# A change to a kernel

A Trainium2 kernel in Tile for eight cores. Each change is traced through the code before it is run; then its result is given, and at the end why.

## The inputs

From the reference program:

~~~python
kernel_name = 'mk_seq_preln_d2_jaxref_r4_504046'
~~~

The reference program's inputs, by name, type and shape, before any split over the cores:

~~~text
L0_attn_y_all: bfloat16 [4, 2048, 256]
L0_attn_Wq: bfloat16 [64, 256]
L0_attn_bq: bfloat16 [64]
L0_attn_Wk: bfloat16 [64, 256]
L0_attn_bk: bfloat16 [64]
L0_attn_Wv: bfloat16 [64, 256]
L0_attn_bv: bfloat16 [64]
L0_attn_Wo: bfloat16 [256, 64]
L0_attn_bo: bfloat16 [256]
L0_ffn_weight: bfloat16 [256, 256]
L0_ffn_bias: bfloat16 [256]
L1_attn_W_Q: bfloat16 [256, 256]
L1_attn_W_K: bfloat16 [256, 256]
L1_attn_W_V: bfloat16 [256, 256]
L1_attn_W_O: bfloat16 [256, 256]
L1_ffn_W_r: bfloat16 [256, 256]
L1_ffn_W_k: bfloat16 [256, 256]
L1_ffn_W_v: bfloat16 [256, 256]
L1_ffn_mu_r: bfloat16 [256]
L1_ffn_mu_k: bfloat16 [256]
~~~

## The kernel

This version passes the check below. Parts that the changes do not touch are left out, as marked.

~~~python
import heapq
from contextlib import ExitStack
import ml_dtypes
import numpy as np
from concourse import bass, mybir
from concourse.libnrt import ArmIdentity, get_dma_mask_from_physical
BF = mybir.dt.bfloat16
F32 = mybir.dt.float32
ALU = mybir.AluOpType
AF = mybir.ActivationFunctionType
AX = mybir.AxisListType
TS = [256] * 8
NCH = len(TS)
BASE = [sum(TS[:i]) for i in range(NCH)]
KBS = [(c, o) for c in range(NCH) for o in range(TS[c] // 128)]
FAST = 4
BIG = 76.0
LSTAG = [0, 7000, 7000, 8000, 9000, 9000, 10000, 10000]
def run(streams):
    done, started, heap, seq = {}, {}, [], 0
    pend = dict(streams)
    while pend or heap:
        for nm in list(pend):
            fn, deps, dt = pend[nm]
            if all((d[2:] in started) if d.startswith("s:") else (d in done) for d in deps):
                t0 = max([0] + [started[d[2:]] if d.startswith("s:") else done[d] for d in deps]) + dt
                started[nm] = t0
                heapq.heappush(heap, (t0, seq, nm, fn()))
                seq += 1
                del pend[nm]
        t, _, nm, g = heapq.heappop(heap)
        try:
            dt = next(g)
            heapq.heappush(heap, (t + dt, seq, nm, g))
            seq += 1
        except StopIteration:
            done[nm] = t
def input_shard_spec():
    return {
        "L0_attn_y_all": (("core_a", "core_b"), None, None),
        "L1_attn_W_Q": ("hbm", None),
        "L1_attn_W_K": ("hbm", None),
        "L1_attn_W_V": ("hbm", None),
    }
def _tables():
# ... lines 46 to 49 left out
    for L in sorted(set(TS)):
# ... lines 51 to 62 left out
    t["negtri"] = np.tile(np.where(p[None, :] <= p[:, None], 0.0, -1e30), (1, 4)).astype(bf)
# ... lines 64 to 66 left out
    t["cos"] = np.tile(np.cos(ang).astype(np.float32).T, (8, 1)).astype(bf)
    t["sin"] = np.tile(np.sin(ang).astype(np.float32).T, (8, 1)).astype(bf)
# ... lines 69 to 87 left out
def kernel(tc, ins, outs):
    nc = tc.nc
    dve, act, pool, pe, sp = nc.vector, nc.scalar, nc.gpsimd, nc.tensor, nc.sync
    EP = mybir.EngineType.Pool
    ES = mybir.EngineType.SP
# ... lines 93 to 102 left out
    with ExitStack() as es:
        cp = es.enter_context(tc.sbuf_pool(name="const", bufs=1))
        wp = es.enter_context(tc.sbuf_pool(name="work", bufs=2))
        w1 = es.enter_context(tc.sbuf_pool(name="work1", bufs=2))
        wf_ = es.enter_context(tc.sbuf_pool(name="workf", bufs=8))
        wb_ = es.enter_context(tc.sbuf_pool(name="workb", bufs=16))
        pw = es.enter_context(tc.sbuf_pool(name="pexp", bufs=4))
        dp = es.enter_context(tc.tile_pool(name="dram", bufs=1, space=bass.MemoryType.DRAM))
        psS = es.enter_context(tc.psum_pool(name="psS", bufs=2))
        psA = es.enter_context(tc.psum_pool(name="psA", bufs=1))
        psM = es.enter_context(tc.psum_pool(name="psM", bufs=3))
        def ct(shape, dt, name):
            return cp.tile(shape, dt, name=name)
        def mm():
            return psM.tile([128, 512], F32, name="mm")
        def mmb():
            return psM.tile([128, 1024], BF, name="mmb", tag="mm")
        def tf(n, name):
            return wf_.tile([128, 512], F32, name=name, tag="f")[:, 0:n]
        def tb(n, name):
            return wb_.tile([128, 512], BF, name=name, tag="b")[:, 0:n]
        h_sp = sp.partition_id() % 2
        y = a0["y_all"]
        xin = [ct([128, TS[c] // 128, 256], BF, f"xin{c}") for c in range(NCH)]
        def load_x(c):
            o = TS[c] // 2
            nb = o // 128
            sp.dma_start(out=xin[c][:, 0:nb, :],
                         in_=y[0, bass.ds(h_sp * o + BASE[c], o), :].rearrange("(i p) d -> p i d", p=128))
            sp.dma_start(out=xin[c][:, nb:2 * nb, :],
                         in_=y[0, bass.ds(h_sp * (-o) + (BASE[c] + o), o), :].rearrange("(i p) d -> p i d", p=128))
        def ldw(name, shape, src, e, dt=BF):
            t_ = ct(shape, dt, "raw_" + name)
            e.dma_start(out=t_[:], in_=src)
            return t_
        def wfull(w):
            return w[:, :].rearrange("(i p) d -> p i d", p=128)
# ... lines 140 to 158 left out
        MQ = ct([128, 256], BF, "MQ")
        MK = {}
        for L in sorted(set(TS)):
            MK[L] = ct([128, L // 128, L // 2], BF, f"MK{L}")
        def load_mk(L):
            sp.dma_start(out=MK[L][:], in_=tabs[f"mk{L}"][bass.ds(h_sp, 1), :, :, :].rearrange("o p j q -> p (o j) q"))
# ... lines 165 to 176 left out
        KZ = [ct([128, 8, TS[c]], BF, f"KZ{c}") for c in range(NCH)]
# ... lines 178 to 199 left out
        VA = [ct([128, TS[c] // 128, 8, 17], BF, f"VA{c}") for c in range(NCH)]
        QG0 = [ct([68, TS[c]], BF, f"QG0_{c}") for c in range(NCH)]
        QG1 = [ct([128, TS[c]], BF, f"QG1_{c}") for c in range(NCH)]
        XT = [ct([128, 2, 2, TS[c] // 2], BF, f"XT{c}") for c in range(NCH)]
        XH = [ct([128, 256], F32, f"XH{c}") for c in range(NCH)]
        X2 = [ct([128, TS[c] // 256, 256], F32, f"X2_{c}") for c in range(NCH)]
        CT = [ct([128, TS[c] + 1], BF, f"CT{c}") for c in range(NCH)]
        RC = [ct([128, 2, max(TS[c] // 2 + 1, 129)], BF, f"RC{c}") for c in range(NCH)]
        SBG = [c >= NCH - 2 for c in range(NCH)]
        GB = [ct([128, 8, TS[c]], BF, f"GB{c}") if SBG[c] else dp.tile([8, 128, TS[c]], BF, name=f"GB{c}") for c in range(NCH)]
# ... lines 210 to 226 left out
        def init_chunk(e, c):
            e.memset(KT0[c][64:65, :], 1.0)
            e.memset(V0[c][:, :, 64:65], 1.0)
            e.memset(VA[c][:, :, :, 16:17], 1.0)
            e.memset(QG1[c][0:64, :], 0.0)
# ... lines 232 to 238 left out
        def tr(outap, inap):
            n = inap.shape[0]
            pe.transpose(outap, inap, ident[0:n, 0:n])
        K20 = float(2 ** 20 + 1)
        MAG = float(1.5 * 2 ** 14)
# ... lines 244 to 246 left out
        def prep_l0():
            act.copy(bk0[:], bk0b[:])
            act.copy(bq0[:], bq0b[:])
            act.activation(bq8[:], bq0b[:], AF.Copy, scale=0.125)
            ps = mmb()
            for k in range(2):
                tr(ps[:, k * 128:(k + 1) * 128], wkq[:, k * 128:(k + 1) * 128])
            for k in range(2):
# ... lines 255 to 259 left out
            act.copy(Wo0[0:64, 0:256], ps[0:64, 512:768])
        def prep_l0b():
            act.copy(bvp[:, 64:65], bv0b[:])
            ps = mm()
            pe.matmul(ps[0:65, 0:256], bvp[:], Wo0[0:64, 0:256], start=True, stop=True)
            dve.tensor_tensor(Wo0[64:65, 0:256], ps[64:65, 0:256], bo0b[64:65, :], ALU.add)
            src = f0w[:].rearrange("p i d -> p (i d)")
            q0 = tf(512, "q0")
            q1 = tf(512, "q1")
            q2 = tf(512, "q2")
            fo = tb(512, "fo")
            act.activation(q0, src, AF.Copy, scale=K20)
            dve.tensor_tensor(q1, q0, src, ALU.subtract)
            dve.tensor_tensor(q2, q0, q1, ALU.subtract)
            dve.tensor_scalar(fo, q2, MAG, MAG, ALU.add, ALU.subtract)
            ps = mmb()
            for k in range(2):
                for i in range(2):
                    tr(ps[:, k * 256 + i * 128:k * 256 + (i + 1) * 128], fo[:, i * 256 + k * 128:i * 256 + (k + 1) * 128])
            dve.tensor_scalar(Wf0[:].rearrange("p k d -> p (k d)"), ps[:, 0:512], 448.0, -448.0, ALU.min, ALU.max)
        W1 = {}
        def prep_qkv():
            for nm, raw, sc in (("k", w1k, 1.0), ("q", w1q, 0.25), ("v", w1v, 1.0)):
                ps = mmb()
                for k in range(2):
                    tr(ps[:, k * 128:(k + 1) * 128], raw[:, k * 128:(k + 1) * 128])
                W = ct([128, 2, 128], BF, "W1" + nm)
                act.activation(W[:].rearrange("p k d -> p (k d)"), ps[:, 0:256], AF.Copy, scale=sc)
                W1[nm] = W
                if nm != "v":
                    R = ct([128, 2, 128], BF, "W1r" + nm)
                    s4 = ps[:, 0:256].rearrange("p (kh t d) -> p kh t d", t=2, d=8)
                    d4 = R[:].rearrange("p k (h t d) -> p (k h) t d", t=2, d=8)
                    act.activation(d4[:, :, 0, :], s4[:, :, 1, :], AF.Copy, scale=-sc)
                    act.activation(d4[:, :, 1, :], s4[:, :, 0, :], AF.Copy, scale=sc)
                    W1[nm + "r"] = R
        def tr_full(raw):
            ps = mmb()
            for k in range(2):
                for i in range(2):
                    tr(ps[:, k * 256 + i * 128:k * 256 + (i + 1) * 128], raw[:, i, k * 128:(k + 1) * 128])
            return ps
        WF = {}
        mu = ct([128, 2, 2], F32, "mu")
        omu = ct([128, 2, 2], F32, "omu")
        def prep_f():
# ... lines 306 to 308 left out
            WOT = ct([128, 2, 256], BF, "WOT")
            dve.tensor_copy(WOT[:].rearrange("p k d -> p (k d)"), ps[:, 0:512])
            WF["o"] = WOT
            for nm, raw, mi in (("r", wr, 0), ("k", wk, 1)):
                ps = tr_full(raw)
                A = ct([128, 2, 256], BF, "WA" + nm)
                B = ct([128, 2, 256], BF, "WB" + nm)
# ... lines 316 to 323 left out
        def LN(src, n, tag, engs, odt=BF):
            st = wp.tile([128, n, 6], F32, name=f"st_{tag}{n}")
            mv = wp.tile([128, n, 2], F32, name=f"mv_{tag}{n}")
            rs = wp.tile([128, n], F32, name=f"rs_{tag}{n}")
            o = wf_.tile([128, 512], F32, name="ln_" + tag, tag="f") if odt == F32 else w1.tile([128, n * 256], BF, name=f"ln_{tag}{n}")
            o = o[:, 0:n * 256].rearrange("p (i d) -> p i d", d=256)
            for i in range(n):
                dve.bn_stats(st[:, i, :], src[:, i, :])
                dve.bn_aggr(mv[:, i, :], st[:, i, :])
            pool.tensor_scalar(rs[:], mv[:, :, 1], 1e-5, None, ALU.add)
            pool.tensor_tensor(rs[:], rs[:], nhalf[:, 0:n], ALU.pow)
            if "g" in engs or "a" in engs:
                nb = wp.tile([128, n], F32, name=f"nb_{tag}{n}")
                dve.scalar_tensor_tensor(nb[:], mv[:, :, 0], -1.0, rs[:], ALU.mult, ALU.mult)
            for i in range(n):
                if engs[i] == "v":
                    dve.tensor_scalar(o[:, i, :], src[:, i, :], mv[:, i, 0:1], rs[:, i:i + 1], ALU.subtract, ALU.mult)
                elif engs[i] == "g":
                    pool.tensor_scalar(o[:, i, :], src[:, i, :], rs[:, i:i + 1], nb[:, i:i + 1], ALU.mult, ALU.add)
                else:
                    act.activation(o[:, i, :], src[:, i, :], AF.Identity, bias=nb[:, i:i + 1], scale=rs[:, i:i + 1])
            return o
        def transp(src, n, ps):
            for i in range(n):
                for k in range(2):
                    tr(ps[:, (k * n + i) * 128:(k * n + i + 1) * 128], src[:, i, k * 128:(k + 1) * 128])
        def emit_main(coll):
            semi = [0]
            def newsem():
                semi[0] += 1
                return coll.sems[semi[0] - 1]
            def rank_of(arm):
                return arm.logical % 8
            def target(arm, r):
                return inv[arm.logical - arm.logical % 8 + r]
            def send(arm, dst_rank, dst_ap, src_ap, sem):
                pa = target(arm, dst_rank)
                mask = get_dma_mask_from_physical(arm.pa.phys, pa.phys)
                coll.remote_dma(dst_ap, src_ap, remote_sem=sem, pid=pa.pnc, routing_id=pa.rid, dma_engine_mask=mask)
                return bin(mask).count("1")
            xhs = [newsem() for _ in range(NCH)]
            def L0(c):
                T = TS[c]
                O = T // 2
# ... lines 368 to 370 left out
                x = xin[c]
                xn = LN(x, nb, "a", "va" if fast else "vv")
                yield 2500 if nb == 2 else 4000
                ps = mmb()
                transp(xn, nb, ps)
                xT = w1.tile([128, 2, T], BF, name=f"xT0_{T}")
                dve.tensor_copy(xT[:].rearrange("p k t -> p (k t)"), ps[:, 0:2 * T])
                yield 1000
                pk = mm()
                for k in range(2):
                    pe.matmul(pk[0:64, 0:T], Wkq[:, k, 0:64], xT[:, k, :], start=k == 0, stop=k == 1)
                if fast:
                    act.activation(KT0[c][0:64, :], pk[0:64, 0:T], AF.Identity, bias=bk0[:])
                else:
                    dve.tensor_scalar(KT0[c][0:64, :], pk[0:64, 0:T], bk0[:], None, ALU.add)
                pq = mm()
                for k in range(2):
                    pe.matmul(pq[0:64, 0:O], Wkq[:, k, 64:128], xT[:, k, 0:O], start=k == 0, stop=k == 1)
                if fast:
                    act.activation(QT0[c][0:64, :], pq[0:64, 0:O], AF.Identity, bias=bq8[:], scale=0.125)
                else:
                    dve.tensor_scalar(QT0[c][0:64, :], pq[0:64, 0:O], bq0[:], 0.125, ALU.add, ALU.mult)
                pv = mm()
                for i in range(nb):
                    for k in range(2):
                        pe.matmul(pv[:, i * 64:(i + 1) * 64], xT[:, k, i * 128:(i + 1) * 128], Wv0[:, k, :],
# ... lines 397 to 402 left out
                yield 1500 if nb == 2 else 2200
                sq = w1.tile([64, 768], BF, name="sq0")
                pool.tensor_tensor(sq[:, 0:T], KT0[c][0:64, :], KT0[c][0:64, :], ALU.mult)
                pn = mm()
                pe.matmul(pn[0:65, 0:T], sel0[0:64, :], sq[:, 0:T], start=True, stop=True)
                kl = wp.tile([65, 1], F32, name="kl0")
                if c == 0:
                    dve.reduce_max(km0[c][64:65, :], pn[64:65, 0:T], AX.X)
                    exact0(c, 0)
                else:
                    dve.reduce_max(kl[64:65, :], pn[64:65, 0:T], AX.X)
                    dve.tensor_tensor(km0[c][64:65, :], kl[64:65, :], km0[c - 1][64:65, :], ALU.max)
                    kb_ = wp.tile([65, 1], F32, name="kb0")
                    dve.tensor_scalar(kb_[64:65, :], km0[c][64:65, :], -1.0 / 16, BIG, ALU.mult, ALU.add)
                    pool.tensor_tensor(sq[:, 512:512 + O], QT0[c][0:64, :], QT0[c][0:64, :], ALU.mult)
                    pn2 = mm()
                    pe.matmul(pn2[0:65, 0:O], sel0[0:64, :], sq[:, 512:512 + O], start=True, stop=True)
                    dve.tensor_scalar(QT0[c][64:65, :], pn2[64:65, 0:O], -4.0, kb_[64:65, :], ALU.mult, ALU.add)
                yield 2000
                kbs = [kb for kb in KBS if kb[0] <= c]
                per = 512 // O
                av = mm()
                for g0 in range(0, len(kbs), per):
                    grp = kbs[g0:g0 + per]
                    S = mm()
                    for s, (cc, j) in enumerate(grp):
                        st = s == 0
                        if cc == c:
                            pe.matmul(S[:, s * O:(s + 1) * O], ident[:], MK[T][:, j, :], start=st, stop=False, skip_group_check=True)
                            st = False
                        pe.matmul(S[:, s * O:(s + 1) * O], KT0[cc][:, j * 128:(j + 1) * 128], QT0[c][:], start=st, stop=True,
                                  skip_group_check=True)
                    P = tb(512, "P0")
                    act.activation(P[:, 0:len(grp) * O], S[:, 0:len(grp) * O], AF.Exp)
                    for s, (cc, j) in enumerate(grp):
                        pe.matmul(av[0:65, 0:O], V0[cc][:, j, :], P[:, s * O:(s + 1) * O],
                                  start=(g0 + s == 0), stop=(g0 + s == len(kbs) - 1))
                    yield 900 if g0 + per < len(kbs) else 1700
                cx = wp.tile([65, 256], BF, name="cx0")
# ... lines 442 to 444 left out
                    dve.tensor_copy(cx[:, 0:O], av[0:65, 0:O])
                x1 = w1.tile([128, no, 256], F32, name=f"x1_{no}")
                for i in range(no):
                    po = mm()
                    pe.matmul(po[:, 0:257], cx[:, i * 128:(i + 1) * 128], Wo0[:], start=True, stop=True)
                    rc_ = wp.tile([128, 1], F32, name="rc0")
                    dve.reciprocal(rc_[:], po[:, 256:257])
# ... lines 452 to 454 left out
                xf = LN(x1, no, "b", ("a" if fast else "v") * no, F32).rearrange("p i d -> p (i d)")
                W = no * 256
                yield 2500
                qd, qe, xq = tf(W, "qd"), tf(W, "qe"), tb(W, "xq")
                dve.scalar_tensor_tensor(qd, xf, K20, xf, ALU.mult, ALU.subtract)
                dve.scalar_tensor_tensor(qe, xf, K20, qd, ALU.mult, ALU.subtract)
                dve.tensor_scalar(xq, qe, MAG, MAG, ALU.add, ALU.subtract)
                yield 1300 if no == 1 else 2000
                ps = mmb()
                transp(xq.rearrange("p (i d) -> p i d", d=256), no, ps)
                xqT = tb(2 * O, "xqT")
                dve.tensor_scalar(xqT, ps[:, 0:2 * O], 448.0, -448.0, ALU.min, ALU.max)
                yield 900
                pf = mm()
                for i in range(no):
                    for k in range(2):
                        pe.matmul(pf[:, i * 256:(i + 1) * 256], xqT[:, k * O + i * 128:k * O + (i + 1) * 128], Wf0[:, k, :],
# ... lines 472 to 474 left out
                yield 1000
                xn2 = LN(X2[c], no, "c", ("a" if fast else "v") * no)
                yield 2300
                ps = mmb()
                transp(xn2, no, ps)
                xs = tb(2 * O, "xs")
                if fast:
                    act.copy(xs, ps[:, 0:2 * O])
                else:
# ... lines 484 to 498 left out
                        coll.wait_inc(xhs[c], 16, acquire=[XH[c][0:1, :]], expected_ns=1500)
                yield 2200
            def exact0(c, t):
                pe_ = mm()
                pe.matmul(pe_[:, 0:256], ident[:], MQ[:], start=True, stop=False)
                pe.matmul(pe_[:, 0:256], QT0[c][0:64, 0:128], KT0[c][0:64, :], start=False, stop=True)
                m0_ = wp.tile([128, 1], F32, name="m0_")
                dve.tensor_reduce(mn0[:, 64:65], pe_[:, 0:256], AX.X, ALU.max, negate=True)
                pm_ = mm()
                pe.matmul(pm_[0:65, 0:128], mn0[:], ident[:], start=True, stop=True)
                dve.tensor_copy(QT0[c][64:65, 0:128], pm_[64:65, 0:128])
            def P1(c):
                T = TS[c]
                xt = XT[c]
                psl = slice(BASE[c], BASE[c] + T)
                nb = T // 128
                fast = c < FAST
                def proj(w):
                    ps = mm()
                    for k in range(2):
                        pe.matmul(ps[:, 0:T], W1[w][:, k, :], xt[:, :, k, :], start=k == 0, stop=k == 1)
                    return ps[:, 0:T]
                def rope(a, b):
                    t1, t2 = tb(T, "t1"), tb(T, "t2")
                    dve.tensor_tensor(t1, proj(a), cosT[:, psl], ALU.mult)
                    dve.tensor_tensor(t2, proj(b), sinT[:, psl], ALU.mult)
                    return t1, t2
                t1, t2 = rope("k", "kr")
                kr = tb(T, "krot")
                dve.tensor_tensor(kr, t1, t2, ALU.add)
                yield 1500
                for j in range(4):
# ... lines 531 to 540 left out
                dve.tensor_tensor(QG0[c][0:64, :], t1[0:64, :], t2[0:64, :], ALU.add)
                dve.tensor_tensor(QG1[c][64:128, :], t1[64:128, :], t2[64:128, :], ALU.add)
                yield 1500
                pv = mm()
                for i in range(nb):
                    sl, bi = (i * 128) // (T // 2), (i * 128) % (T // 2)
                    for k in range(2):
# ... lines 548 to 552 left out
                else:
                    dve.tensor_copy(VA[c][:, :, :, 0:16], vsrc)
                yield 700
                ksq, qsq = tb(T, "ksq"), tb(T, "qsq")
                pool.tensor_tensor(ksq, kr, kr, ALU.mult)
                pk = mm()
                pe.matmul(pk[0:68, 0:T], sel1[:], ksq, start=True, stop=True)
                yield 600
                if c == 0:
# ... lines 562 to 567 left out
                kl = wp.tile([68, 1], F32, name="kl1")
                dve.reduce_max(kl[:], pk[0:68, 0:T], AX.X)
                dve.tensor_tensor(km1[c][:], kl[:], km1[c - 1][:], ALU.max)
                kb_ = wp.tile([68, 1], F32, name="kb1")
                dve.tensor_scalar(kb_[:], km1[c][:], -1.0 / 8, BIG, ALU.mult, ALU.add)
                pool.tensor_tensor(qsq[0:64, :], QG0[c][0:64, :], QG0[c][0:64, :], ALU.mult)
                pool.tensor_tensor(qsq[64:128, :], QG1[c][64:128, :], QG1[c][64:128, :], ALU.mult)
                pq = mm()
                pe.matmul(pq[0:68, 0:T], sel1[:], qsq, start=True, stop=True)
                if fast:
                    act.activation(QG0[c][64:68, :], pq[64:68, 0:T], AF.Identity, bias=kb_[64:68, :], scale=-2.0)
# ... lines 579 to 582 left out
            def exact1(c, t):
                last = BASE[c] // 128 + t
                mx = None
                for kb in range(last + 1):
                    kc, ki = KBS[kb]
                    ko = ki * 128
                    S = psS.tile([128, 1024], F32, name="S")
                    for g in range(2):
# ... lines 591 to 593 left out
                        Q = QG0[c] if g == 0 else QG1[c]
# ... lines 595 to 598 left out
                    mb = wp.tile([128, 8], F32, name="mx")
# ... lines 600 to 602 left out
                    else:
                        m2 = wp.tile([128, 8], F32, name="mx2")
                        dve.tensor_tensor(m2[:], mx[:], mb[:], ALU.max)
                        mx = m2
                dve.tensor_scalar(mxn[:, 64:68], mx[:, 0:4], -1.0, None, ALU.mult)
                dve.tensor_scalar(mxn[:, 0:4], mx[:, 4:8], -1.0, None, ALU.mult)
                pm = mm()
                pe.matmul(pm[0:68, 0:128], mxn[:], ident[:], start=True, stop=True)
                dve.tensor_copy(QG0[c][64:68, t * 128:(t + 1) * 128], pm[64:68, 0:128])
                dve.tensor_copy(QG1[c][0:4, t * 128:(t + 1) * 128], pm[0:4, 0:128])
            def A1(c):
                T = TS[c]
                nqb = T // 128
                b0 = BASE[c] // 128
                cb = w1.tile([128, nqb, 128], BF, name=f"cb{nqb}")
# ... lines 618 to 620 left out
                def unit(av, kb, h0, ob, first):
# ... lines 622 to 627 left out
                    Q = QG0[c] if g == 0 else QG1[c]
                    S = psS.tile([128, 1024], F32, name="S")
# ... lines 630 to 636 left out
                    P = pw.tile([128, 1024], BF, name="P", tag="P")
                    P3 = P[:].rearrange("p (i q) -> p i q", i=hp)
                    act.activation(P3[:, :, 0:w], S[:].rearrange("p (i q) -> p i q", i=hp)[:, :, 0:w], AF.Exp)
                    for i in range(hp):
                        for qb in range(off // 128, nqb):
                            o = ob(h0 + i, qb)
                            pe.matmul(av[:, o:o + 17], P3[:, i, qb * 128 - off:(qb + 1) * 128 - off], VA[kc][:, ki, h0 + i, :],
                                      start=(first and i == 0 and qb == 0),
                                      stop=(kb == nkb - 1), skip_group_check=True)
                def finish(av, s):
                    a4 = av[:].rearrange("p (b d) -> p b d", d=17)
                    dve.tensor_copy(SUM1[:, c, s, :], a4[:, :, 16])
                    rc_ = wp.tile([128, 16], F32, name="rc1")
                    dve.reciprocal(rc_[:], SUM1[:, c, s, :])
                    H = 4 if T == 512 else 8
                    dst = cb[:].rearrange("p q (g h d) -> p g q h d", h=H, d=16)[:, s if T == 512 else 0]
                    dve.tensor_tensor(dst, a4[:, :, 0:16].rearrange("p (q h) d -> p q h d", h=H),
                                      rc_[:].rearrange("p (q h o) -> p q h o", h=H, o=1).broadcast_to([128, 16 // H, H, 16]), ALU.mult)
                if T == 512:
                    for g in range(2):
                        av = psA.tile([128, 272], F32, name="av")
# ... lines 658 to 662 left out
                else:
                    av = psA.tile([128, 272], F32, name="av")
# ... lines 665 to 667 left out
                            yield 930
                    finish(av, 0)
                    dve.tensor_copy(SUM1[:, c, 1, :], SUM1[:, c, 0, :])
                ps = mmb()
                for qb in range(nqb):
                    tr(ps[:, qb * 128:(qb + 1) * 128], cb[:, qb, :])
                if c > 0:
# ... lines 675 to 677 left out
                O = T // 2
# ... lines 679 to 686 left out
            def F(c):
                T = TS[c]
                O = T // 2
                no = O // 128
                n3 = no + 1
                W = no * 256
                x3 = w1.tile([128, n3, 256], F32, name=f"x3_{n3}")
                po = mm()
                for i in range(no):
                    for s in range(2):
                        pe.matmul(po[:, i * 256:(i + 1) * 256], RC[c][:, s, 1 + i * 128:1 + (i + 1) * 128], WF["o"][:, s, :],
                                  start=(i == 0 and s == 0), stop=s == 1, skip_group_check=True)
                ph = mm()
                for s in range(2):
                    pe.matmul(ph[:, 0:256], RC[c][:, s, 0:128], WF["o"][:, s, :], start=s == 0, stop=s == 1)
                dve.tensor_tensor(x3[:, 0:no, :].rearrange("p i d -> p (i d)"), po[:, 0:W], X2[c][:].rearrange("p i d -> p (i d)"), ALU.add)
                dve.tensor_tensor(x3[:, no, :], ph[:, 0:256], XH[c][:], ALU.add)
                yield 1200
                xn = LN(x3, n3, "d", "v" * n3)
                yield 3300
                ps = mmb()
                transp(xn, n3, ps)
                xt = wp.tile([128, 2, O + 1], BF, name=f"xt3_{O}")
                p4 = ps[:, 0:2 * n3 * 128].rearrange("p (k t) -> p k t", k=2)
                dve.tensor_copy(xt[:, :, 1:O + 1], p4[:, :, 0:O])
                dve.tensor_copy(xt[:, :, 0:1], p4[:, :, O:O + 1])
                yield 1200
                pk = mm()
                for fb in range(2):
                    n = 0
                    for A, o in (("kA", 1), ("kB", 0)):
                        for k in range(2):
                            pe.matmul(pk[:, fb * O:(fb + 1) * O], WF[A][:, k, fb * 128:(fb + 1) * 128], xt[:, k, o:o + O],
                                      start=(fb == 0 and n == 0), stop=n == 3, skip_group_check=True)
                            n += 1
                rk, k2 = tb(2 * O, "rk"), tb(2 * O, "k2")
                dve.tensor_scalar(rk, pk[:, 0:2 * O], 0.0, None, ALU.max)
                dve.tensor_tensor(k2, rk, rk, ALU.mult)
                yield 1600
                pr = mm()
                for i in range(no):
                    n = 0
                    for A, o in (("rA", 1), ("rB", 0)):
                        for k in range(2):
                            pe.matmul(pr[:, i * 256:(i + 1) * 256], xt[:, k, o + i * 128:o + (i + 1) * 128], WF[A][:, k, :],
                                      start=(i == 0 and n == 0), stop=n == 3, skip_group_check=True)
                            n += 1
                th, u, ot = tf(W, "th"), tf(W, "u"), tb(W, "ot")
                act.activation(th, pr[:, 0:W], AF.Tanh, scale=0.5)
                yield 1000
                pv = mm()
                for i in range(no):
                    for fb in range(2):
                        pe.matmul(pv[:, i * 256:(i + 1) * 256], k2[:, fb * O + i * 128:fb * O + (i + 1) * 128], WF["v"][:, fb, :],
                                  start=(i == 0 and fb == 0), stop=fb == 1, skip_group_check=True)
                dve.scalar_tensor_tensor(u, th, 1.0, pv[:, 0:W], ALU.add, ALU.mult)
                dve.tensor_tensor(ot, u, x3[:, 0:no, :].rearrange("p i d -> p (i d)"), ALU.add)
                yield 1500
                sem = newsem()
                for arm in tc.SwitchCoreId([EP, ES], n=128):
# ... lines 747 to 762 left out
            def once(fn):
                fn()
                yield 100
            def init_rest():
                for c in range(1, NCH):
                    init_chunk(dve, c)
            run(dict(
# ... lines 770 to 772 left out
                + [(f"L{c}", (lambda c=c: L0(c), [f"s:L{c - 1}"] if c else ["W0"], LSTAG[c])) for c in range(NCH)]
                + [(f"P{c}", (lambda c=c: P1(c), [f"L{c}", "W1"], 0)) for c in range(NCH)]
                + [(f"A{c}", (lambda c=c: A1(c), [f"P{c}"] + ([f"A{c - 1}"] if c else []), 300)) for c in range(NCH)]
                + [(f"F{c}", (lambda c=c: F(c), [f"A{c}", "WF"], 2500)) for c in range(NCH)]))
        shared = [t_[:] for t_ in XT + XH + RC + GB]
        with tc.collective(replica_groups=[list(range(8))], sems=4 * NCH, shared_outs=shared) as coll:
            emit_main(coll)
~~~

## The check

Each version is built for the chip and then run in the instruction-level simulator with its race detector on. The run must end, and the outputs must be finite and agree with the reference within bounds. A version can fail by a data race, a semaphore race, a deadlock, NaN or inf, wrong values, a read of memory that it has not written, or a refusal by the build. The simulator fills memory that was never written with NaN and refuses most reads of bytes that still belong to an earlier tile. Tile gives a tile its slot at its first write; tiles of one tag take their slots in the order in which the code first writes them, while other ready work may be reordered; a deadlock over slots is found when the kernel is built.

## Change 1, to the kernel above

~~~diff
--- before.py
+++ after.py
@@ -15,7 +15,8 @@
 KBS = [(c, o) for c in range(NCH) for o in range(TS[c] // 128)]
 FAST = 4
 BIG = 76.0
-LSTAG = [0, 7000, 7000, 8000, 9000, 9000, 10000, 10000]
+LSTAG = [0, 8000, 8000, 8000, 8000, 8000, 8000, 8000]
+FDEF = [4, 5, 5, 6, 6, 6, 7, 7]
 def run(streams):
     done, started, heap, seq = {}, {}, [], 0
     pend = dict(streams)
@@ -104,23 +105,34 @@
         cp = es.enter_context(tc.sbuf_pool(name="const", bufs=1))
         wp = es.enter_context(tc.sbuf_pool(name="work", bufs=2))
         w1 = es.enter_context(tc.sbuf_pool(name="work1", bufs=2))
-        wf_ = es.enter_context(tc.sbuf_pool(name="workf", bufs=8))
-        wb_ = es.enter_context(tc.sbuf_pool(name="workb", bufs=16))
         pw = es.enter_context(tc.sbuf_pool(name="pexp", bufs=4))
         dp = es.enter_context(tc.tile_pool(name="dram", bufs=1, space=bass.MemoryType.DRAM))
         psS = es.enter_context(tc.psum_pool(name="psS", bufs=2))
         psA = es.enter_context(tc.psum_pool(name="psA", bufs=1))
-        psM = es.enter_context(tc.psum_pool(name="psM", bufs=3))
+        psL = es.enter_context(tc.psum_pool(name="psL", bufs=2))
+        psP = es.enter_context(tc.psum_pool(name="psP", bufs=1))
         def ct(shape, dt, name):
             return cp.tile(shape, dt, name=name)
-        def mm():
-            return psM.tile([128, 512], F32, name="mm")
-        def mmb():
-            return psM.tile([128, 1024], BF, name="mmb", tag="mm")
-        def tf(n, name):
-            return wf_.tile([128, 512], F32, name=name, tag="f")[:, 0:n]
-        def tb(n, name):
-            return wb_.tile([128, 512], BF, name=name, tag="b")[:, 0:n]
+        def psum(stream):
+            pl = psL if stream == "L" else psP
+            def mm():
+                return pl.tile([128, 512], F32, name="mm" + stream, tag="mm")
+            def mmb():
+                return pl.tile([128, 1024], BF, name="mmb" + stream, tag="mm")
+            return mm, mmb
+        def scratch(stream, nf, nb_):
+            pf = es.enter_context(tc.sbuf_pool(name="f" + stream, bufs=nf))
+            pb = es.enter_context(tc.sbuf_pool(name="b" + stream, bufs=nb_))
+            def tf(n, name):
+                return pf.tile([128, 512], F32, name=name + stream, tag="f")[:, 0:n]
+            def tb(n, name):
+                return pb.tile([128, 512], BF, name=name + stream, tag="b")[:, 0:n]
+            return tf, tb
+        mmL, mmbL = psum("L")
+        mmP, mmbP = psum("P")
+        tfL, tbL = scratch("L", 4, 6)
+        tfP, tbP = scratch("P", 1, 8)
+        tfF, tbF = scratch("F", 2, 4)
         h_sp = sp.partition_id() % 2
         y = a0["y_all"]
         xin = [ct([128, TS[c] // 128, 256], BF, f"xin{c}") for c in range(NCH)]
@@ -248,7 +260,7 @@
             act.copy(bk0[:], bk0b[:])
             act.copy(bq0[:], bq0b[:])
             act.activation(bq8[:], bq0b[:], AF.Copy, scale=0.125)
-            ps = mmb()
+            ps = mmbL()
             for k in range(2):
                 tr(ps[:, k * 128:(k + 1) * 128], wkq[:, k * 128:(k + 1) * 128])
             for k in range(2):
@@ -260,19 +272,19 @@
             act.copy(Wo0[0:64, 0:256], ps[0:64, 512:768])
         def prep_l0b():
             act.copy(bvp[:, 64:65], bv0b[:])
-            ps = mm()
+            ps = mmL()
             pe.matmul(ps[0:65, 0:256], bvp[:], Wo0[0:64, 0:256], start=True, stop=True)
             dve.tensor_tensor(Wo0[64:65, 0:256], ps[64:65, 0:256], bo0b[64:65, :], ALU.add)
             src = f0w[:].rearrange("p i d -> p (i d)")
-            q0 = tf(512, "q0")
-            q1 = tf(512, "q1")
-            q2 = tf(512, "q2")
-            fo = tb(512, "fo")
+            q0 = tfL(512, "q0")
+            q1 = tfL(512, "q1")
+            q2 = tfL(512, "q2")
+            fo = tbL(512, "fo")
             act.activation(q0, src, AF.Copy, scale=K20)
             dve.tensor_tensor(q1, q0, src, ALU.subtract)
             dve.tensor_tensor(q2, q0, q1, ALU.subtract)
             dve.tensor_scalar(fo, q2, MAG, MAG, ALU.add, ALU.subtract)
-            ps = mmb()
+            ps = mmbL()
             for k in range(2):
                 for i in range(2):
                     tr(ps[:, k * 256 + i * 128:k * 256 + (i + 1) * 128], fo[:, i * 256 + k * 128:i * 256 + (k + 1) * 128])
@@ -280,7 +292,7 @@
         W1 = {}
         def prep_qkv():
             for nm, raw, sc in (("k", w1k, 1.0), ("q", w1q, 0.25), ("v", w1v, 1.0)):
-                ps = mmb()
+                ps = mmbP()
                 for k in range(2):
                     tr(ps[:, k * 128:(k + 1) * 128], raw[:, k * 128:(k + 1) * 128])
                 W = ct([128, 2, 128], BF, "W1" + nm)
@@ -294,7 +306,7 @@
                     act.activation(d4[:, :, 1, :], s4[:, :, 0, :], AF.Copy, scale=sc)
                     W1[nm + "r"] = R
         def tr_full(raw):
-            ps = mmb()
+            ps = mmbP()
             for k in range(2):
                 for i in range(2):
                     tr(ps[:, k * 256 + i * 128:k * 256 + (i + 1) * 128], raw[:, i, k * 128:(k + 1) * 128])
@@ -325,7 +337,7 @@
             st = wp.tile([128, n, 6], F32, name=f"st_{tag}{n}")
             mv = wp.tile([128, n, 2], F32, name=f"mv_{tag}{n}")
             rs = wp.tile([128, n], F32, name=f"rs_{tag}{n}")
-            o = wf_.tile([128, 512], F32, name="ln_" + tag, tag="f") if odt == F32 else w1.tile([128, n * 256], BF, name=f"ln_{tag}{n}")
+            o = tfL(512, "ln_" + tag) if odt == F32 else w1.tile([128, n * 256], BF, name=f"ln_{tag}{n}")
             o = o[:, 0:n * 256].rearrange("p (i d) -> p i d", d=256)
             for i in range(n):
                 dve.bn_stats(st[:, i, :], src[:, i, :])
@@ -371,26 +383,26 @@
                 x = xin[c]
                 xn = LN(x, nb, "a", "va" if fast else "vv")
                 yield 2500 if nb == 2 else 4000
-                ps = mmb()
+                ps = mmbL()
                 transp(xn, nb, ps)
                 xT = w1.tile([128, 2, T], BF, name=f"xT0_{T}")
                 dve.tensor_copy(xT[:].rearrange("p k t -> p (k t)"), ps[:, 0:2 * T])
                 yield 1000
-                pk = mm()
+                pk = mmL()
                 for k in range(2):
                     pe.matmul(pk[0:64, 0:T], Wkq[:, k, 0:64], xT[:, k, :], start=k == 0, stop=k == 1)
                 if fast:
                     act.activation(KT0[c][0:64, :], pk[0:64, 0:T], AF.Identity, bias=bk0[:])
                 else:
                     dve.tensor_scalar(KT0[c][0:64, :], pk[0:64, 0:T], bk0[:], None, ALU.add)
-                pq = mm()
+                pq = mmL()
                 for k in range(2):
                     pe.matmul(pq[0:64, 0:O], Wkq[:, k, 64:128], xT[:, k, 0:O], start=k == 0, stop=k == 1)
                 if fast:
                     act.activation(QT0[c][0:64, :], pq[0:64, 0:O], AF.Identity, bias=bq8[:], scale=0.125)
                 else:
                     dve.tensor_scalar(QT0[c][0:64, :], pq[0:64, 0:O], bq0[:], 0.125, ALU.add, ALU.mult)
-                pv = mm()
+                pv = mmL()
                 for i in range(nb):
                     for k in range(2):
                         pe.matmul(pv[:, i * 64:(i + 1) * 64], xT[:, k, i * 128:(i + 1) * 128], Wv0[:, k, :],
@@ -403,7 +415,7 @@
                 yield 1500 if nb == 2 else 2200
                 sq = w1.tile([64, 768], BF, name="sq0")
                 pool.tensor_tensor(sq[:, 0:T], KT0[c][0:64, :], KT0[c][0:64, :], ALU.mult)
-                pn = mm()
+                pn = mmL()
                 pe.matmul(pn[0:65, 0:T], sel0[0:64, :], sq[:, 0:T], start=True, stop=True)
                 kl = wp.tile([65, 1], F32, name="kl0")
                 if c == 0:
@@ -415,16 +427,16 @@
                     kb_ = wp.tile([65, 1], F32, name="kb0")
                     dve.tensor_scalar(kb_[64:65, :], km0[c][64:65, :], -1.0 / 16, BIG, ALU.mult, ALU.add)
                     pool.tensor_tensor(sq[:, 512:512 + O], QT0[c][0:64, :], QT0[c][0:64, :], ALU.mult)
-                    pn2 = mm()
+                    pn2 = mmL()
                     pe.matmul(pn2[0:65, 0:O], sel0[0:64, :], sq[:, 512:512 + O], start=True, stop=True)
                     dve.tensor_scalar(QT0[c][64:65, :], pn2[64:65, 0:O], -4.0, kb_[64:65, :], ALU.mult, ALU.add)
                 yield 2000
                 kbs = [kb for kb in KBS if kb[0] <= c]
                 per = 512 // O
-                av = mm()
+                av = mmL()
                 for g0 in range(0, len(kbs), per):
                     grp = kbs[g0:g0 + per]
-                    S = mm()
+                    S = mmL()
                     for s, (cc, j) in enumerate(grp):
                         st = s == 0
                         if cc == c:
@@ -432,7 +444,7 @@
                             st = False
                         pe.matmul(S[:, s * O:(s + 1) * O], KT0[cc][:, j * 128:(j + 1) * 128], QT0[c][:], start=st, stop=True,
                                   skip_group_check=True)
-                    P = tb(512, "P0")
+                    P = tbL(512, "P0")
                     act.activation(P[:, 0:len(grp) * O], S[:, 0:len(grp) * O], AF.Exp)
                     for s, (cc, j) in enumerate(grp):
                         pe.matmul(av[0:65, 0:O], V0[cc][:, j, :], P[:, s * O:(s + 1) * O],
@@ -445,7 +457,7 @@
                     dve.tensor_copy(cx[:, 0:O], av[0:65, 0:O])
                 x1 = w1.tile([128, no, 256], F32, name=f"x1_{no}")
                 for i in range(no):
-                    po = mm()
+                    po = mmL()
                     pe.matmul(po[:, 0:257], cx[:, i * 128:(i + 1) * 128], Wo0[:], start=True, stop=True)
                     rc_ = wp.tile([128, 1], F32, name="rc0")
                     dve.reciprocal(rc_[:], po[:, 256:257])
@@ -455,17 +467,17 @@
                 xf = LN(x1, no, "b", ("a" if fast else "v") * no, F32).rearrange("p i d -> p (i d)")
                 W = no * 256
                 yield 2500
-                qd, qe, xq = tf(W, "qd"), tf(W, "qe"), tb(W, "xq")
+                qd, qe, xq = tfL(W, "qd"), tfL(W, "qe"), tbL(W, "xq")
                 dve.scalar_tensor_tensor(qd, xf, K20, xf, ALU.mult, ALU.subtract)
                 dve.scalar_tensor_tensor(qe, xf, K20, qd, ALU.mult, ALU.subtract)
                 dve.tensor_scalar(xq, qe, MAG, MAG, ALU.add, ALU.subtract)
                 yield 1300 if no == 1 else 2000
-                ps = mmb()
+                ps = mmbL()
                 transp(xq.rearrange("p (i d) -> p i d", d=256), no, ps)
-                xqT = tb(2 * O, "xqT")
+                xqT = tbL(2 * O, "xqT")
                 dve.tensor_scalar(xqT, ps[:, 0:2 * O], 448.0, -448.0, ALU.min, ALU.max)
                 yield 900
-                pf = mm()
+                pf = mmL()
                 for i in range(no):
                     for k in range(2):
                         pe.matmul(pf[:, i * 256:(i + 1) * 256], xqT[:, k * O + i * 128:k * O + (i + 1) * 128], Wf0[:, k, :],
@@ -475,9 +487,9 @@
                 yield 1000
                 xn2 = LN(X2[c], no, "c", ("a" if fast else "v") * no)
                 yield 2300
-                ps = mmb()
+                ps = mmbL()
                 transp(xn2, no, ps)
-                xs = tb(2 * O, "xs")
+                xs = tbL(2 * O, "xs")
                 if fast:
                     act.copy(xs, ps[:, 0:2 * O])
                 else:
@@ -499,12 +511,12 @@
                         coll.wait_inc(xhs[c], 16, acquire=[XH[c][0:1, :]], expected_ns=1500)
                 yield 2200
             def exact0(c, t):
-                pe_ = mm()
+                pe_ = mmL()
                 pe.matmul(pe_[:, 0:256], ident[:], MQ[:], start=True, stop=False)
                 pe.matmul(pe_[:, 0:256], QT0[c][0:64, 0:128], KT0[c][0:64, :], start=False, stop=True)
                 m0_ = wp.tile([128, 1], F32, name="m0_")
                 dve.tensor_reduce(mn0[:, 64:65], pe_[:, 0:256], AX.X, ALU.max, negate=True)
-                pm_ = mm()
+                pm_ = mmL()
                 pe.matmul(pm_[0:65, 0:128], mn0[:], ident[:], start=True, stop=True)
                 dve.tensor_copy(QT0[c][64:65, 0:128], pm_[64:65, 0:128])
             def P1(c):
@@ -514,17 +526,17 @@
                 nb = T // 128
                 fast = c < FAST
                 def proj(w):
-                    ps = mm()
+                    ps = mmP()
                     for k in range(2):
                         pe.matmul(ps[:, 0:T], W1[w][:, k, :], xt[:, :, k, :], start=k == 0, stop=k == 1)
                     return ps[:, 0:T]
                 def rope(a, b):
-                    t1, t2 = tb(T, "t1"), tb(T, "t2")
+                    t1, t2 = tbP(T, "t1"), tbP(T, "t2")
                     dve.tensor_tensor(t1, proj(a), cosT[:, psl], ALU.mult)
                     dve.tensor_tensor(t2, proj(b), sinT[:, psl], ALU.mult)
                     return t1, t2
                 t1, t2 = rope("k", "kr")
-                kr = tb(T, "krot")
+                kr = tbP(T, "krot")
                 dve.tensor_tensor(kr, t1, t2, ALU.add)
                 yield 1500
                 for j in range(4):
@@ -541,7 +553,7 @@
                 dve.tensor_tensor(QG0[c][0:64, :], t1[0:64, :], t2[0:64, :], ALU.add)
                 dve.tensor_tensor(QG1[c][64:128, :], t1[64:128, :], t2[64:128, :], ALU.add)
                 yield 1500
-                pv = mm()
+                pv = mmP()
                 for i in range(nb):
                     sl, bi = (i * 128) // (T // 2), (i * 128) % (T // 2)
                     for k in range(2):
@@ -553,9 +565,9 @@
                 else:
                     dve.tensor_copy(VA[c][:, :, :, 0:16], vsrc)
                 yield 700
-                ksq, qsq = tb(T, "ksq"), tb(T, "qsq")
+                ksq, qsq = tbP(T, "ksq"), tbP(T, "qsq")
                 pool.tensor_tensor(ksq, kr, kr, ALU.mult)
-                pk = mm()
+                pk = mmP()
                 pe.matmul(pk[0:68, 0:T], sel1[:], ksq, start=True, stop=True)
                 yield 600
                 if c == 0:
@@ -572,7 +584,7 @@
                 dve.tensor_scalar(kb_[:], km1[c][:], -1.0 / 8, BIG, ALU.mult, ALU.add)
                 pool.tensor_tensor(qsq[0:64, :], QG0[c][0:64, :], QG0[c][0:64, :], ALU.mult)
                 pool.tensor_tensor(qsq[64:128, :], QG1[c][64:128, :], QG1[c][64:128, :], ALU.mult)
-                pq = mm()
+                pq = mmP()
                 pe.matmul(pq[0:68, 0:T], sel1[:], qsq, start=True, stop=True)
                 if fast:
                     act.activation(QG0[c][64:68, :], pq[64:68, 0:T], AF.Identity, bias=kb_[64:68, :], scale=-2.0)
@@ -606,7 +618,7 @@
                         mx = m2
                 dve.tensor_scalar(mxn[:, 64:68], mx[:, 0:4], -1.0, None, ALU.mult)
                 dve.tensor_scalar(mxn[:, 0:4], mx[:, 4:8], -1.0, None, ALU.mult)
-                pm = mm()
+                pm = mmP()
                 pe.matmul(pm[0:68, 0:128], mxn[:], ident[:], start=True, stop=True)
                 dve.tensor_copy(QG0[c][64:68, t * 128:(t + 1) * 128], pm[64:68, 0:128])
                 dve.tensor_copy(QG1[c][0:4, t * 128:(t + 1) * 128], pm[0:4, 0:128])
@@ -637,13 +649,20 @@
                     P = pw.tile([128, 1024], BF, name="P", tag="P")
                     P3 = P[:].rearrange("p (i q) -> p i q", i=hp)
                     act.activation(P3[:, :, 0:w], S[:].rearrange("p (i q) -> p i q", i=hp)[:, :, 0:w], AF.Exp)
-                    for i in range(hp):
-                        for qb in range(off // 128, nqb):
-                            o = ob(h0 + i, qb)
-                            pe.matmul(av[:, o:o + 17], P3[:, i, qb * 128 - off:(qb + 1) * 128 - off], VA[kc][:, ki, h0 + i, :],
-                                      start=(first and i == 0 and qb == 0),
-                                      stop=(kb == nkb - 1), skip_group_check=True)
+                    def avs():
+                        for i in range(hp):
+                            for qb in range(off // 128, nqb):
+                                o = ob(h0 + i, qb)
+                                pe.matmul(av[:, o:o + 17], P3[:, i, qb * 128 - off:(qb + 1) * 128 - off], VA[kc][:, ki, h0 + i, :],
+                                          start=(first and i == 0 and qb == 0),
+                                          stop=(kb == nkb - 1), skip_group_check=True)
+                    avq.append(avs)
+                    if len(avq) > 2:
+                        avq.pop(0)()
+                avq = []
                 def finish(av, s):
+                    while avq:
+                        avq.pop(0)()
                     a4 = av[:].rearrange("p (b d) -> p b d", d=17)
                     dve.tensor_copy(SUM1[:, c, s, :], a4[:, :, 16])
                     rc_ = wp.tile([128, 16], F32, name="rc1")
@@ -668,7 +687,7 @@
                             yield 930
                     finish(av, 0)
                     dve.tensor_copy(SUM1[:, c, 1, :], SUM1[:, c, 0, :])
-                ps = mmb()
+                ps = mmbP()
                 for qb in range(nqb):
                     tr(ps[:, qb * 128:(qb + 1) * 128], cb[:, qb, :])
                 if c > 0:
@@ -691,12 +710,12 @@
                 n3 = no + 1
                 W = no * 256
                 x3 = w1.tile([128, n3, 256], F32, name=f"x3_{n3}")
-                po = mm()
+                po = mmP()
                 for i in range(no):
                     for s in range(2):
                         pe.matmul(po[:, i * 256:(i + 1) * 256], RC[c][:, s, 1 + i * 128:1 + (i + 1) * 128], WF["o"][:, s, :],
                                   start=(i == 0 and s == 0), stop=s == 1, skip_group_check=True)
-                ph = mm()
+                ph = mmP()
                 for s in range(2):
                     pe.matmul(ph[:, 0:256], RC[c][:, s, 0:128], WF["o"][:, s, :], start=s == 0, stop=s == 1)
                 dve.tensor_tensor(x3[:, 0:no, :].rearrange("p i d -> p (i d)"), po[:, 0:W], X2[c][:].rearrange("p i d -> p (i d)"), ALU.add)
@@ -704,14 +723,14 @@
                 yield 1200
                 xn = LN(x3, n3, "d", "v" * n3)
                 yield 3300
-                ps = mmb()
+                ps = mmbP()
                 transp(xn, n3, ps)
                 xt = wp.tile([128, 2, O + 1], BF, name=f"xt3_{O}")
                 p4 = ps[:, 0:2 * n3 * 128].rearrange("p (k t) -> p k t", k=2)
                 dve.tensor_copy(xt[:, :, 1:O + 1], p4[:, :, 0:O])
                 dve.tensor_copy(xt[:, :, 0:1], p4[:, :, O:O + 1])
                 yield 1200
-                pk = mm()
+                pk = mmP()
                 for fb in range(2):
                     n = 0
                     for A, o in (("kA", 1), ("kB", 0)):
@@ -719,11 +738,11 @@
                             pe.matmul(pk[:, fb * O:(fb + 1) * O], WF[A][:, k, fb * 128:(fb + 1) * 128], xt[:, k, o:o + O],
                                       start=(fb == 0 and n == 0), stop=n == 3, skip_group_check=True)
                             n += 1
-                rk, k2 = tb(2 * O, "rk"), tb(2 * O, "k2")
+                rk, k2 = tbF(2 * O, "rk"), tbF(2 * O, "k2")
                 dve.tensor_scalar(rk, pk[:, 0:2 * O], 0.0, None, ALU.max)
                 dve.tensor_tensor(k2, rk, rk, ALU.mult)
                 yield 1600
-                pr = mm()
+                pr = mmP()
                 for i in range(no):
                     n = 0
                     for A, o in (("rA", 1), ("rB", 0)):
@@ -731,10 +750,10 @@
                             pe.matmul(pr[:, i * 256:(i + 1) * 256], xt[:, k, o + i * 128:o + (i + 1) * 128], WF[A][:, k, :],
                                       start=(i == 0 and n == 0), stop=n == 3, skip_group_check=True)
                             n += 1
-                th, u, ot = tf(W, "th"), tf(W, "u"), tb(W, "ot")
+                th, u, ot = tfF(W, "th"), tfF(W, "u"), tbF(W, "ot")
                 act.activation(th, pr[:, 0:W], AF.Tanh, scale=0.5)
                 yield 1000
-                pv = mm()
+                pv = mmP()
                 for i in range(no):
                     for fb in range(2):
                         pe.matmul(pv[:, i * 256:(i + 1) * 256], k2[:, fb * O + i * 128:fb * O + (i + 1) * 128], WF["v"][:, fb, :],
@@ -773,7 +792,7 @@
                 + [(f"L{c}", (lambda c=c: L0(c), [f"s:L{c - 1}"] if c else ["W0"], LSTAG[c])) for c in range(NCH)]
                 + [(f"P{c}", (lambda c=c: P1(c), [f"L{c}", "W1"], 0)) for c in range(NCH)]
                 + [(f"A{c}", (lambda c=c: A1(c), [f"P{c}"] + ([f"A{c - 1}"] if c else []), 300)) for c in range(NCH)]
-                + [(f"F{c}", (lambda c=c: F(c), [f"A{c}", "WF"], 2500)) for c in range(NCH)]))
+                + [(f"F{c}", (lambda c=c: F(c), [f"A{c}", "WF"] + ([f"s:A{FDEF[c]}"] if FDEF[c] > c else []), 2500)) for c in range(NCH)]))
         shared = [t_[:] for t_ in XT + XH + RC + GB]
         with tc.collective(replica_groups=[list(range(8))], sems=4 * NCH, shared_outs=shared) as coll:
             emit_main(coll)
~~~

### Trace

1. The hunks, in order.
   - `LSTAG` becomes 8000 per chunk, and `FDEF` is new.
   - `psM` (3 banks) becomes `psL` (2) and `psP` (1). `workf`/`workb` become scratch pools L (4 f, 6 b), P (1 f, 8 b) and F (2 f, 4 b).
   - The prep functions: `prep_l0`, `prep_l0b` use L; `prep_qkv`, `tr_full` use the P bank.
   - `LN` takes its F32 output from `tfL`.
   - `L0` and `exact0` use psL, `tfL`, `tbL`. `P1`, `exact1` and the tail of `A1` use psP and `tbP`.
   - `unit` queues its AV matmuls in `avq`, and `finish` drains them.
   - `F` uses psP, `tbF`, `tfF`.
   - The stream list gives `F{c}` the extra dependency `s:A{FDEF[c]}`.

2. Space. PSUM: psS holds two tiles of 1024 F32, 4 KiB, so 4 banks. psA needs 1088 bytes, so 1 bank; psL 2, psP 1. The total is 8 banks, which the Trainium skill's PSUM page gives as 8 of 2 KiB per partition. SBUF scratch was 8 x 2 + 16 x 1 = 32 KiB per partition and is now 6 x 2 + 18 x 1 = 30 KiB, since `tfP` is never called. There is no growth.

3. Names. `mm`, `mmb`, `tf`, `tb` no longer exist at kernel level. Every printed call has a suffix. The omitted lines of `prep_l0`, `prep_f`, `exact1` and `unit` cannot be checked for a leftover call; no guess is made there.

4. psL with two slots. `av` is held across yields while each group takes an `S`. Can two chunks hold an `av` together, leaving no slot for `S`? With T=256, O=128, the yields before attention are 2500, 1000, 1500, 2000, so attention starts at +7000. For c=7, `kbs` has 16 entries and `per` is 4, giving 4 groups: 900 x 3 + 1700 = 4400, ending at +11400. The next chunk's attention starts at 8000 + 7000 = +15000. The two `av` never overlap. The neighbour's `ps` at +10500 is a short tile, emptied by `dve.tensor_copy(xT...)` in its own step. One `av` and one passing tile fit in two slots.

5. `tfL` with four slots: `ln_b`, `qd`, `qe` are three per chunk, each freed by the chain ending in `xq`, and prep uses `q0`, `q1`, `q2`. The next chunk's `ln_b` comes 8000 later, after that chain at +15900 in the earlier one. Enough slots.

6. `avq`. Calls 1 and 2 append; call 3 appends and pops entry 1; so entries 2 and 3 stay when call 4 writes its `P`. Live `P` tiles are then 3 of `bufs=4`. Order is FIFO, so the `start=(first and ...)` matmul still goes first into `av`. The closure captures the locals of its own `unit` call. `while avq: avq.pop(0)()` runs before `SUM1` is read. This part holds.

7. psP with one slot, within one stream. `rope` evaluates `proj(a)`, consumes it, then `proj(b)`: fine. `P1`'s `pk` is read by `dve.reduce_max(kl[:], ...)` before `pq` is written. In `F`, `ph` is written in code before the reader of `po`. Does one F alone lock? `ph`'s first matmul waits for `po`'s release; the reader `dve.tensor_tensor(x3[:, 0:no, :]..., po[:, 0:W], X2[c]...)` needs only `po`, `X2` and a slot for `x3`. It sits on another engine and does not depend on `ph`. So one F proceeds, provided that `x3` gets a slot.

8. So where does `x3` live? `x3 = w1.tile([128, n3, 256], F32, name=f"x3_{n3}")`: no=1, n3=2, one name for all chunks, pool `work1` with `bufs=2`. It stays live from the first step of F to `dve.tensor_tensor(ot, u, x3[:, 0:no, :]...)`, at +1200+3300+1200+1600+1000 = +8300. A third F within that span has to wait for the first.

9. Which F streams overlap? `FDEF = [4, 5, 5, 6, 6, 6, 7, 7]`: F3, F4 and F5 all wait on `s:A6`. `A6` needs `A5` done and starts at least 300 later, and A streams are chained, so A3, A4, A5 are done before `started["A6"]`. For all three, `t0 = max(...) + 2500` has the same maximum: `started["A6"]`, or `done["WF"]` if that is later. In `pend` the F entries follow the A entries, so all three are pushed in one pass with equal t0 and rising `seq`. The heap pops F3, F4, F5 for their first steps before any second step, which is due at t0 + 1200.

10. The emitted order at that point, for psP tag `mm`: F3 `po`, `ph`; F4 `po`, `ph`; F5 `po`, `ph`; later F3 `ps`. Other streams may put short tiles between. For `x3_2`: F3, F4, F5.
    - F3 takes `x3` slot 1, F4 takes slot 2; their `po` and `ph` drain through the single bank.
    - F5 `po` is written into the bank. Its only reader is the add into F5's `x3`, which needs a slot, hence F3's (or F4's) `x3` released.
    - F3's `x3` is released only after `ot`, which needs `u`, `pv`, `th`, `pr`, `k2`, `pk`, `xt` and so F3's `ps` in psP.
    - F3 `ps` comes after F5 `po` in the order of the tag, and the one bank is held by F5 `po`.

    The cycle closes: F5 `po` -> F5 `x3` -> F3 `x3` release -> F3 `ps` -> F5 `po`. F4's release needs its own later `ps` as well, so it does not help.

11. Could reordering escape it? Ready work may move, but first writes within a tag keep code order, and the adds of F5 are not ready. The older version let F start at `A{c}` done + 2500 each, with chained A streams and three psM banks; three equal start times are new here.

12. The rest. `FDEF` creates no cycle in `run`, since no A depends on an F. The semaphore count is unchanged: the same `newsem` calls occur, only in another order that every core shares. F1 and F2 also start together on `s:A5`, but two `x3` slots serve two streams; F0 may add a third, depending on A's length.

13. Weighing: the slot cycle among F3, F4 and F5 rests on printed lines and holds for any duration of A, so it is met when the kernel is built. No earlier fault appears in the printed code. The forecast is a deadlock over `x3_2` and the single psP bank.

Verdict before the run: it deadlocks (chance of passing: 5 in 100).

### Result

The version deadlocked.

~~~text
concourse.bass_interp.DeadlockException: Deadlock detected!
Tile mmP_10515 (needed by I-10516, InstMatmult from kernel.py::759) is waiting for a slot of tag 'mm' of pool 'psP' (bufs=1); all of that tag's slots are held by mmP_10510.
Tile uF_10483 (needed by I-10513, InstTensorScalarPtr from kernel.py::761) is waiting for a slot of tag 'f' of pool 'fF' (bufs=2); all of that tag's slots are held by thF_10482, thF_10491.
Tile cb2_13477 (needed by I-14235, InstTensorTensor from kernel.py::672) is waiting for a slot of tag 'cb2' (without tag= or offset=, a tile's tag is its name) of pool 'work1' (bufs=2); all of that tag's slots are held by cb2_10242, cb2_11665.
If the tiles on a line above must be live at the same time, raise bufs= for their tag or give some of them another tag.
Core 0, ins I-10514, InstTensorTensor from kernel.py::762 deadlocked waiting for instruction I-10513, InstTensorScalarPtr from kernel.py::761 to complete in instruction I-10514
Core 0, ins I-10517, InstMatmult from kernel.py::759 deadlocked waiting for instruction I-10516, InstMatmult from kernel.py::759 to start in instruction I-10517
Core 0, ins I-10518, InstTensorScalarPtr from kernel.py::761 deadlocked waiting for instruction I-10517, InstMatmult from kernel.py::759 to complete in instruction I-10518
Core 0, ins I-10518, InstTensorScalarPtr from kernel.py::761 deadlocked waiting for instruction I-10513, InstTensorScalarPtr from kernel.py::761 to start in instruction I-10518
Core 0, ins I-10519, InstTensorTensor from kernel.py::762 deadlocked waiting for instruction I-10518, InstTensorScalarPtr from kernel.py::761 to complete in instruction I-10519
Core 0, ins I-10519, InstTensorTensor from kernel.py::762 deadlocked waiting for instruction I-10514, InstTensorTensor from kernel.py::762 to start in instruction I-10519
Core 0, ins I-10550, BassTileSwitchBlock from kernel.py::765 deadlocked waiting for instruction I-10514, InstTensorTensor from kernel.py::762 to complete in instruction I-10550
[cut]
~~~

## Trying a fix

The trace blamed `x3`; the message names pool `fF`. thF_10482 and thF_10491 fill its two slots and uF_10483 waits. Equal `FDEF` entries give equal t0, so two F streams step together, likely F1 and F2 (both `s:A5`): code order is first `th`, second `th`, then first `u`. A `th` leaves only after its own `u`. mmP_10510, the first `pv`, waits for that `u` and keeps the psP bank from mmP_10515, the second `pv` (line 759). The cb2 line is likely an A stream stuck behind that bank. The printed message is cut. `FDEF` set this off. More `fF` slots would leave the F3, F4, F5 cycle over `x3` of step 10. The repair must keep F bodies from interleaving, so each F also waits for the previous F; deferral stays.

~~~diff
--- before.py
+++ after.py
@@ -793,5 +793,5 @@
                 + [(f"P{c}", (lambda c=c: P1(c), [f"L{c}", "W1"], 0)) for c in range(NCH)]
                 + [(f"A{c}", (lambda c=c: A1(c), [f"P{c}"] + ([f"A{c - 1}"] if c else []), 300)) for c in range(NCH)]
-                + [(f"F{c}", (lambda c=c: F(c), [f"A{c}", "WF"] + ([f"s:A{FDEF[c]}"] if FDEF[c] > c else []), 2500)) for c in range(NCH)]))
+                + [(f"F{c}", (lambda c=c: F(c), [f"A{c}", "WF"] + ([f"F{c - 1}"] if c else []) + ([f"s:A{FDEF[c]}"] if FDEF[c] > c else []), 2500)) for c in range(NCH)]))
         shared = [t_[:] for t_ in XT + XH + RC + GB]
         with tc.collective(replica_groups=[list(range(8))], sems=4 * NCH, shared_outs=shared) as coll:
~~~

One F at a time needs two `fF` slots, at most three of four `bF` slots and one `x3`, so both F cycles close. No L, P or A depends on an F, so `run` still ends, and no byte of space is added. The risk is a second fault behind the first: psP with one bank shared by P, A and F, or psL with two, in lines left out. The printed users of both empty their tile without a later one. Chance of passing: 80 in 100.

The patched version passed the check.

The build passes, so the printed waits are gone; that F1 and F2 were the pair, and that the `x3` cycle existed, stays unproven, as does a chip run. The patch cures the fault and gives up all interleaving of the F streams in code order. "must keep F bodies from interleaving" is too strong: more slots under each affected tag could do. Equal `FDEF` entries do not start F6 and F7 together. In psL, `av` does wait for later `S` tiles.

## Why change 1 failed

The checker's stated behaviour decides: a tile takes its slot at its first write, and tiles of one tag do so in code order. Two interleaved F streams make three first writes of tag `f` before the first release, on two slots. Before the change `workf` had `bufs=8`, psM had three banks, and no `FDEF` gave F streams a common start.

On a chip. The build stops while the instructions are being ordered, so no program exists and nothing reaches a chip.

The trace in hindsight. The forecast of a deadlock was right, its cause was not. Step 9's equal start times are the right mechanism, but step 10 followed it to `x3_2` with F3, F4 and F5, which the printed message does not name.

Step 12 passed over the likely pair with "two `x3` slots serve two streams", counting one tag only.

Step 13, "No earlier fault appears in the printed code", is false: the `f` cycle needs only two F streams, so F1 and F2 can meet it before F3 to F5.

The single psP bank does take part. The `x3_2` cycle was not run by itself; the patched version lacks it, since `F{c - 1}` chains F. Step 3 left omitted calls open; the build got past them.

To carry over. When a change splits a scratch pool and also lets copies of one stream start together, list the first writes of each tag in the interleaved order, across the yields, against `bufs`. Do this for every tag that the stream uses, including one whose tile count just fits a single copy.
